# Four-fold unrolling of the counting-sort loops on ScalarE, VectorE and TensorE

A Trainium2 kernel in raw Bass, reviewed for correctness before it was run.

## The reference

~~~python
import numpy as np
import jax
import jax.numpy as jnp
def _softmax(x, axis=-1):
    return jax.nn.softmax(x, axis=axis)
def _gelu(x):
    return jax.nn.gelu(x, approximate=True)
def _silu(x):
    return jax.nn.silu(x)
def _sigmoid(x):
    return jax.nn.sigmoid(x)
def _layernorm(x, axis=-1, eps=1e-05):
    m = jnp.mean(x, axis=axis, keepdims=True)
    v = jnp.var(x, axis=axis, keepdims=True)
    return (x - m) / jnp.sqrt(v + eps)
def _scatter_add(tgt, idx, src, axis=0):
    return tgt.at[idx].add(src)
def _segment_sum(src, seg, n):
    return jax.ops.segment_sum(src, seg, n)
kernel_name = 'mk_gnn_resnorm_d2_gnn_r64_3d7cb6'
def setup_inputs(seed: int=0):
    np.random.seed(seed)
    _w = jnp.asarray
    def _rec_inputs():
        import jax
        import jax.numpy as jnp
        _gk = jax.random.key(seed)
        x = -0.0003713 + 1 * jax.random.normal(jax.random.fold_in(_gk, 1), (50000, 256), jnp.float32)
        src = jax.random.randint(jax.random.fold_in(_gk, 2), (12500,), 0, 50000, jnp.int32)
        dst = jnp.minimum((50000 * jax.random.uniform(jax.random.fold_in(_gk, 3), (12500,)) ** 2.0).astype(jnp.int32), 49999)
        _o = jnp.argsort(dst, stable=True)
        src = src[_o]
        dst = dst[_o]
        edge_attr_128 = -5.16925e-05 + 1.00005 * jax.random.normal(jax.random.fold_in(_gk, 11), (12500, 128), jnp.float32)
        return (x, src, dst, edge_attr_128)
    x, src, dst, edge_attr_128 = _rec_inputs()
    def _L0_gnn_setup():
        import jax, jax.numpy as jnp
        import numpy as np
        N_NODES = 50000
        N_EDGES = 12500
        IN_DIM = 256
        OUT_DIM = 256
        HEADS = 1
        EDGE_DIM = 128
        NEG_SLOPE = 0.01
        key = jax.random.key(seed)
        ks = jax.random.split(key, 8)
        x = jax.random.normal(ks[0], (N_NODES, IN_DIM), dtype=jnp.float32)
        edge_index = jax.random.randint(ks[1], (2, N_EDGES), 0, N_NODES, dtype=jnp.int64)
        edge_attr = jax.random.normal(ks[2], (N_EDGES, EDGE_DIM), dtype=jnp.float32)
        hc = HEADS * OUT_DIM
        Wn = jax.random.normal(ks[3], (hc, IN_DIM), dtype=jnp.float32) / np.sqrt(IN_DIM)
        bn = jnp.zeros((hc,), dtype=jnp.float32)
        We = jax.random.normal(ks[4], (hc, EDGE_DIM), dtype=jnp.float32) / np.sqrt(EDGE_DIM)
        be = jnp.zeros((hc,), dtype=jnp.float32)
        attn = jax.random.normal(ks[5], (1, HEADS, OUT_DIM), dtype=jnp.float32) * np.sqrt(2.0 / (HEADS * OUT_DIM + 1))
        return {'x': x, 'edge_index': edge_index, 'edge_attr': edge_attr, 'Wn': Wn, 'bn': bn, 'We': We, 'be': be, 'attn': attn}
    _L0_gnn_all = _L0_gnn_setup()
    _L0_gnn_in = {k: v for k, v in _L0_gnn_all.items() if k in ('Wn', 'bn', 'We', 'be', 'attn')}
    del _L0_gnn_all
    def _L1_gnn_setup():
        import jax, jax.numpy as jnp
        import numpy as np
        N, E, D_IN, D_OUT = (50000, 25000, 256, 256)
        key = jax.random.key(seed)
        k1, k2, k3, k4, k5, k6 = jax.random.split(key, 6)
        x = jax.random.normal(k1, (N, D_IN), dtype=jnp.float32)
        edge_index = jax.random.randint(k2, (2, E), 0, N, dtype=jnp.int64)
        s = 1.0 / np.sqrt(D_IN)
        W1 = jax.random.uniform(k3, (D_OUT, D_IN), minval=-s, maxval=s, dtype=jnp.float32)
        b1 = jax.random.uniform(k4, (D_OUT,), minval=-s, maxval=s, dtype=jnp.float32)
        W2 = jax.random.uniform(k5, (D_OUT, D_IN), minval=-s, maxval=s, dtype=jnp.float32)
        b2 = jax.random.uniform(k6, (D_OUT,), minval=-s, maxval=s, dtype=jnp.float32)
        return {'x': x, 'W1': W1, 'b1': b1, 'W2': W2, 'b2': b2, 'edge_index': edge_index}
    _L1_gnn_all = _L1_gnn_setup()
    _L1_gnn_in = {k: v for k, v in _L1_gnn_all.items() if k in ('W1', 'b1', 'W2', 'b2')}
    del _L1_gnn_all
    return {'x': x, 'src': src, 'dst': dst, 'edge_attr_128': edge_attr_128, 'L0_gnn_Wn': _L0_gnn_in['Wn'], 'L0_gnn_bn': _L0_gnn_in['bn'], 'L0_gnn_We': _L0_gnn_in['We'], 'L0_gnn_be': _L0_gnn_in['be'], 'L0_gnn_attn': _L0_gnn_in['attn'], 'L1_gnn_W1': _L1_gnn_in['W1'], 'L1_gnn_b1': _L1_gnn_in['b1'], 'L1_gnn_W2': _L1_gnn_in['W2'], 'L1_gnn_b2': _L1_gnn_in['b2']}
def reference(x, src, dst, edge_attr_128, L0_gnn_Wn, L0_gnn_bn, L0_gnn_We, L0_gnn_be, L0_gnn_attn, L1_gnn_W1, L1_gnn_b1, L1_gnn_W2, L1_gnn_b2):
    import jax
    import jax.numpy as jnp
    def _L0_gnn_ref(x, edge_index, edge_attr, Wn, bn, We, be, attn):
        import jax, jax.numpy as jnp
        import numpy as np
        N_NODES = 50000
        N_EDGES = 12500
        IN_DIM = 256
        OUT_DIM = 256
        HEADS = 1
        EDGE_DIM = 128
        NEG_SLOPE = 0.01
        N = x.shape[0]
        H, C = (attn.shape[1], attn.shape[2])
        src, dst = (edge_index[0], edge_index[1])
        h = x @ Wn.T + bn
        e = edge_attr @ We.T + be
        xj = h[src].reshape(-1, H, C)
        ee = e.reshape(-1, H, C)
        a = jax.nn.leaky_relu(jnp.sum((xj + ee) * attn, axis=-1), NEG_SLOPE)
        m = jax.ops.segment_max(a, dst, num_segments=N)
        a = jnp.exp(a - m[dst])
        denom = jax.ops.segment_sum(a, dst, num_segments=N)
        a = a / (denom[dst] + 1e-16)
        msg = (xj * a[..., None]).reshape(-1, H * C)
        out = jax.ops.segment_sum(msg, dst, num_segments=N)
        return jax.nn.relu(out)
    def _L1_gnn_ref(x, W1, b1, W2, b2, edge_index):
        import jax, jax.numpy as jnp
        import numpy as np
        N, E, D_IN, D_OUT = (50000, 25000, 256, 256)
        dst = edge_index[0]
        nbr = edge_index[1]
        n = x.shape[0]
        agg = jax.ops.segment_sum(x[nbr], dst, num_segments=n)
        cnt = jax.ops.segment_sum(jnp.ones((nbr.shape[0],), x.dtype), dst, num_segments=n)
        mean = agg / jnp.maximum(cnt, 1.0)[:, None]
        return x @ W1.T + b1 + mean @ W2.T + b2
    edge_index = jnp.stack([src, dst])
    x = _layernorm(x + _L0_gnn_ref(x, edge_index, edge_attr_128, L0_gnn_Wn, L0_gnn_bn, L0_gnn_We, L0_gnn_be, L0_gnn_attn), axis=-1)
    x = _layernorm(x + _L1_gnn_ref(x, L1_gnn_W1, L1_gnn_b1, L1_gnn_W2, L1_gnn_b2, edge_index), axis=-1)
    return x
_drawn_inputs = setup_inputs
def setup_inputs(seed=0):
    import zlib
    import numpy as np
    out = dict(_drawn_inputs(seed))
    spreads = {'L0_gnn_bn': (0.0, 0.267), 'L0_gnn_be': (0.0, 2.0)}
    factors = {}
    for name, (base, spread) in spreads.items():
        noise = np.random.default_rng([zlib.crc32(name.encode()), seed]).standard_normal(out[name].shape)
        drawn = base * np.exp(spread * noise) if base else spread * noise
        out[name] = jnp.asarray(drawn.astype(out[name].dtype))
    for name, factor in factors.items():
        out[name] = (out[name] * factor).astype(out[name].dtype)
    return out
~~~

## The kernel before

This version passed the check below.

Parts that the change does not touch are left out, as marked.

~~~python
from contextlib import ExitStack
import concourse.bass as bass
from concourse import mybir
P = 128
D = 256
DE = 128
GT = 4
LO = 256
XW = D + 1
BIG = 1.0e38
SKIP = 100000.0
EPS = 1e-5
SLOPE = 0.01
TINY = 1e-16
ALU = mybir.AluOpType
ACT = mybir.ActivationFunctionType
F32 = mybir.dt.float32
BF16 = mybir.dt.bfloat16
I32 = mybir.dt.int32
DST, SRC = 0, 1
def wait(eng, sem, value):
    if isinstance(value, int) and value <= 0:
        return
    eng.wait_ge(sem, value)
def steps(eng, n, unroll, head, tail, body):
    lo = -(-head // unroll)
    hi = (n - tail) // unroll
# ... lines 28 to 34 left out
def build(nc, x, src, dst, edge_attr, Wn, bn, We, be, attn, W1, b1, W2, b2, out):
    N = x.shape[0]
    E = src.shape[0]
    T = -(-E // P)
    T = -(-T // GT) * GT
    Q = T // GT
    FT, LT = E // P, E % P
    GN = P * GT
    G = -(-N // GN)
    LP = (N - (G - 1) * GN) // GT
    assert (G - 1) * GN + LP * GT == N and N < 256 * 256 - 1
    PADKEY = float(N)
    HB = -(-(N // LO + 1) // 2)
    assert HB <= P
    EC = 2 * GT
    NEC = FT // EC
    x1_dram = nc.dram_tensor("x1_scratch", [N, D], F32).ap()
    keyrow_dram = [nc.dram_tensor(f"keys_scratch{k}", [T, P], F32).ap() for k in (DST, SRC)]
    order_dram = [nc.dram_tensor(f"order_scratch{k}", [T * P, 3], F32).ap() for k in (DST, SRC)]
    sorted_dram = [nc.dram_tensor(f"sorted_scratch{k}", [T, P], F32).ap() for k in (DST, SRC)]
    with ExitStack() as ctx:
        def sb(name, shape, dt=F32):
            return ctx.enter_context(nc.sbuf_tensor(name, shape, dt))
        def sem(name):
            return ctx.enter_context(nc.semaphore(name))
        def sems(name, n):
            return [sem(f"{name}{i}") for i in range(n)]
        bank = [ctx.enter_context(nc.psum_tensor(f"bank{i}", [P, 512], F32)) for i in range(8)]
        X = sb("X", [P, T, XW])
# ... lines 64 to 158 left out
        s_eau = sem("edge_features_used")
        s_onehot = sems("onehots", 2)
        s_hist = sem("histogram")
        s_rowtot = sem("row_totals")
        s_offs = sem("row_offsets")
        s_base = sem("base_ready")
        s_seed = sem("table_seeded")
        s_kb = [sems(f"key_spread{k}_", 2) for k in (DST, SRC)]
        s_kbu = sems("key_spread_used", 2)
        s_hT = sems("onehot_turned", 2)
# ... lines 169 to 242 left out
        def grp(dram, g, parts=P):
            if isinstance(g, int):
                return dram[g * GN:g * GN + parts * GT].rearrange("(p j) d -> p (j d)", j=GT)
            return dram[0:(G - 1) * GN].rearrange("(g p j) d -> p g (j d)", p=P, j=GT)[:, bass.ds(g, 1), :] \
                .rearrange("p a f -> p (a f)")
        def spread(dram, q):
            v = dram.rearrange("(q j) c -> q (j c)", j=GT)
            return v[bass.ds(q, 1), :].rearrange("a f -> (a f)").partition_broadcast(P)
        def counted(m, u, off, n):
            return m * (4 // n) + (u + off) // n
        def in_range(q, lo, hi):
# ... lines 254 to 262 left out
        def _(sp):
# ... lines 264 to 280 left out
            def features(c, m, u):
                wait_apart(sp, s_eau, EC * (c - 3))
                v = edge_attr[0:NEC * EC * P].rearrange("(c t p) d -> p c t d", p=P, t=EC)
                sp.dma_start(full(xin[u]).rearrange("p (t d) -> p t d", d=DE),
                             v[:, bass.ds(c, 1)].rearrange("p a t d -> p (a t) d")).then_inc(s_ea[u], 16)
            steps(sp, NEC, 4, 4, 0, features)
            c = NEC
            for t in range(NEC * EC, FT + 1):
# ... lines 289 to 292 left out
            for k in (DST, SRC):
                sp.wait_ge(s_keyd, 32)
                def load(q, m, u):
                    wait_apart(sp, s_kbu[k], q - 1)
                    if k == SRC and isinstance(q, int) and q < 2:
                        sp.wait_ge(s_kbu[DST], Q)
                    sp.dma_start(full(kB[u]), spread(keyrow_dram[k], q)).then_inc(s_kb[k][u], 16)
                steps(sp, Q, 2, 2, 0, load)
            sp.wait_ge(s_eau, FT + 1)
            def dense(g, m, u):
# ... lines 303 to 313 left out
                if not isinstance(g, int) or g >= 5:
# ... lines 315 to 317 left out
                    sp.dma_start(grp(out, h, n), full(yout[hu])[0:n]).then_inc(s_yst[hu], 16)
            steps(sp, G + 5, 4, 5, 7, dense)
            sp.wait_ge(s_sortd, 32)
            for k in (DST, SRC):
                def load3(q, m, u):
# ... lines 323 to 326 left out
                    wait_apart(sp, s_sel[k], q - 1)
                    sp.dma_start(full(kB[u]), spread(sorted_dram[k], q)).then_inc(s_kb3[k][u], 16)
                steps(sp, Q, 2, 2, 0, load3)
        @block.gpsimd
        def _(pool):
# ... lines 332 to 339 left out
            g.iota(iota_i[:], pattern=[[1, LO]], base=0, channel_multiplier=0)
            for t in (ident, downshift, firstlast, lastrow, below):
                last = g.memset(t[:], 0.0)
            last = g.memset(above[:], 0.0)
# ... lines 344 to 351 left out
            g.affine_select(out=lastrow[:], in_=lastrow[:], compare_op=ALU.not_equal, fill=1.0, base=1 - P,
                            pattern=[[0, P]], channel_multiplier=1)
            g.affine_select(out=below[:], in_=below[:], compare_op=ALU.is_ge, fill=1.0, base=0,
                            pattern=[[1, P]], channel_multiplier=-1)
            g.affine_select(out=above[:], in_=above[:], compare_op=ALU.is_ge, fill=1.0, base=0,
                            pattern=[[-1, P]], channel_multiplier=1).then_inc(s_const, 1)
            staged = [0, 0, 0]
            def stage(role, idx, h, slot):
                g.tensor_copy(idxs[:, role, slot, :], idx[:, bass.ds(GT * h, GT)]).then_inc(s_idxs[role], 1)
                wait_apart(pool, s_idxs[role], staged[role] + h + 1)
            def at(role, slot, j):
                return bass.IndirectOffsetOnAxis(ap=idxs[:, role, slot, j:j + 1], axis=0)
            def gather(dst_ap, table, where, s):
                g.indirect_dma_start(out=dst_ap, out_offset=None, in_=table, in_offset=where).then_inc(s, 16)
# ... lines 366 to 368 left out
            def scatter_order(k):
# ... lines 370 to 372 left out
                def group(q, m, u):
                    wait_apart(pool, s_scat[k][u], 16 * GT * m)
                    g.tensor_copy(pays[:, u], pay[:, bass.ds(q * GT, GT), :])
                    stage(0, rank_i[k], q, u)
                    for j in range(GT):
                        g.indirect_dma_start(out=order_dram[k], out_offset=at(0, u, j), in_=pays[:, u, j, :],
                                             in_offset=None).then_inc(s_scat[k][u], 16)
                steps(pool, Q, 2, 2, 0, group)
                staged[0] += Q
            scatter_order(DST)
            pool.wait_ge(s_idx, 1)
            pool.wait_ge(s_xones, 1)
            for t in range(T):
                gather(X[:, t, 0:D], x, bass.IndirectOffsetOnAxis(ap=idx_src[DST][:, t:t + 1], axis=0), s_xg)
            scatter_order(SRC)
            pool.wait_ge(s_xg, 16 * T)
# ... lines 389 to 396 left out
            def by_dst(q, m, u):
# ... lines 398 to 409 left out
                if not known or 2 <= q < Q + 2:
# ... lines 411 to 413 left out
                    for j in range(GT):
                        scatter(x1_dram, xin[2 + hu][:, j, :], at(2, hu, j), s_x1sc[hu])
            steps(pool, Q + 3, 4, 4, 4, by_dst)
            staged = [n + Q for n in staged]
            for u in range(2):
# ... lines 419 to 421 left out
            def by_src(q, m, u):
# ... lines 423 to 431 left out
                if not known or 3 <= q < Q + 3:
                    h, hu = q - 3, (u - 3) % 4
                    wait_apart(pool, s_ey[SRC], GT * h + GT)
                    stage(1, idx_out[SRC], h, hu)
                    for j in range(GT):
                        scatter(out, yout[hu][:, j, :], at(1, hu, j), s_ysc[SRC][hu])
            steps(pool, Q + 3, 4, 4, 4, by_src)
            for u in range(4):
                pool.wait_ge(s_ysc[SRC][u], 16 * GT * len(range(u, Q, 4)))
        @block.scalar
        def _(act):
            a = nc.scalar
            def turned_copy(dst_i, src_bank, ready, n_ready, users, copied):
                act.wait_ge(ready, n_ready)
                for s, n in users:
                    wait(act, s, n)
                a.copy(xT[dst_i][:].rearrange("p a b c -> p (a b c)"), src_bank[:, :]).then_inc(copied, 1)
            def root(slot, ready, n, done, rows=P):
                act.wait_ge(ready, n)
                a.activation(std[0:rows, slot, :], mv[0:rows, slot, :, 1], ACT.Sqrt, bias=eps_c[0:rows]).then_inc(done, 1)
            def y_rows(h_par, hu, slot, done, bank_of, rows=P, js=range(GT)):
                for j in js:
                    a.activation(yout[hu][0:rows, j, :], bank_of(j // 2)[0:rows, (j % 2) * D:(j % 2 + 1) * D],
                                 ACT.Identity, bias=nmr[0:rows, slot, j:j + 1],
                                 scale=rstd[0:rows, slot, j:j + 1]).then_inc(done, 1)
            for k in (DST, SRC):
                act.wait_ge(s_keyf, k + 1)
                act.dma_start(keyrow_dram[k], keyrow_f[k][:]).then_inc(s_keyd, 16)
            for k in (DST, SRC):
                act.wait_ge(s_seed, k + 1)
                def table_copy(q, m, u):
                    for j in range(GT):
                        t = q * GT + j
                        wait(act, s_add[k], t)
                        wait(act, s_look[k], t - 1)
                        a.copy(table[j % 2].rearrange("p b c -> p (b c)"), bank[2][0:HB, :]).then_inc(s_tab[k], 1)
                steps(act, Q, 1, 1, 0, table_copy)
            def load_order(k):
                for u in range(2):
                    act.wait_ge(s_scat[k][u], 16 * GT * len(range(u, Q, 2)))
                act.dma_start(ordrow[:], order_dram[k].rearrange("(t p) c -> t p c", p=P)).then_inc(s_ord, 16)
            def store_sorted(k):
                act.wait_ge(s_ordf, k + 1)
                act.dma_start(sorted_dram[k], krow[k][:]).then_inc(s_sortd, 16)
            load_order(DST)
            store_sorted(DST)
            act.wait_ge(s_vu, 1)
            def dense_copy(h, h_par, p):
                turned_copy(2 * h_par + p, bank[p], s_tp, 2 * h + p + 1, [(s_r, 2 * (h - 2) + p + 1)], s_tpc)
            root(0, s_st1, 1, s_sq1)
            root(1, s_st1, 2, s_sq1)
            root(0, s_st1, 3, s_sq1)
            for h in range(2):
                for p in range(2):
                    dense_copy(h, h, p)
            def x_dot(t, par):
                act.wait_ge(s_xprod, t + 1)
                a.activation(junk[:, par, :], junk[:, par, :], ACT.Copy,
                             accum_out=xdot[:, bass.ds(t, 1)]).then_inc(s_xdot, 1)
            def dense(g, m, u, t=None):
                if t is not None:
                    x_dot(t, 0)
                root(2 + u % 2, s_st2, g + 1, s_sq2, parts(g))
                if t is not None:
                    x_dot(t + 1, 1)
                if in_range(g, 0, G - 3):
                    root((u + 1) % 2, s_st1, g + 4, s_sq1, parts(g + 3) if isinstance(g, int) else P)
                act.wait_ge(s_nm2, g + 1)
                wait(act, s_yst[u], 16 * m)
                for p in range(2):
# ... lines 502 to 528 left out
            def by_dst(q, m, u):
# ... lines 530 to 544 left out
                if in_range(q, 3, Q + 3):
                    hu = (u - 3) % 4
                    act.wait_ge(s_enm[DST], q - 2)
                    wait(act, s_ysc[DST][hu], 16 * GT * counted(m, u, -3, 4))
                    y_rows(0, hu, 2 + (u - 3) % 2, s_ey[DST], lambda p: bank[6 + p])
                if in_range(q, 1, Q + 1):
                    root((u - 1) % 2, s_hst2, q, s_hsq)
            steps(act, Q + 3, 4, 8, 4, by_dst)
            for u in range(4):
                act.wait_ge(s_ysc[DST][u], 16 * GT * len(range(u, Q, 4)))
            def by_src(q, m, u):
# ... lines 556 to 567 left out
                if in_range(q, 2, Q + 2):
                    hu = (u - 2) % 4
                    act.wait_ge(s_enm[SRC], q - 1)
                    wait(act, s_ysc[SRC][hu], 16 * GT * counted(m, u, -2, 4))
                    y_rows(0, hu, 2 + u % 2, s_ey[SRC], lambda p: rbank(u % 2, p))
            steps(act, Q + 2, 4, 8, 3, by_src)
        @block.vector
        def _(dve):
# ... lines 576 to 581 left out
            def ts(o, i, s1, s2, o0, o1=None):
                return v.tensor_scalar(o, i, s1, s2, o0, o1) if o1 is not None else v.tensor_scalar(o, i, s1, s2, o0)
            def stt(o, i0, s, i1, o0, o1, **kw):
                return v.scalar_tensor_tensor(out=o, in0=i0, scalar=s, in1=i1, op0=o0, op1=o1, **kw)
            dve.wait_ge(s_const, 3)
# ... lines 587 to 592 left out
            for i in range(3):
# ... lines 594 to 597 left out
                else:
                    for b in range(2):
                        then(stt(bias_sel[:, b, :], bias_up[:, b, :], ident[0:3, i:i + 1], bias_sel[:, b, :],
                                 ALU.mult, ALU.add))
                then(v.tensor_tensor(bias_rest, bias_rest, bias_up, ALU.subtract))
# ... lines 603 to 618 left out
            for k in (DST, SRC):
                dve.wait_ge(s_keyt, k + 1)
                v.tensor_copy(pay[:, :, k], bank[6 + k][:, 0:T])
                then(v.tensor_copy(key_i[:], bank[6 + k][:, 0:T]))
                v.tensor_single_scalar(dig_i[:, 0, :], key_i[:], LO - 1, ALU.bitwise_and)
                then(v.tensor_single_scalar(dig_i[:, 1, :], key_i[:], LO.bit_length() - 1, ALU.arith_shift_right))
                ins = v.tensor_copy(dig_f[k][:], dig_i[:])
                if k == SRC:
                    ins.then_inc(s_dconst, 1)
            then(v.memset(pay[:, FT:T, 2], 0.0))
            def feature_dot(buf, i, t, rows=P):
                f = full(buf)[0:rows, i * DE:(i + 1) * DE]
                stt(f, f, 1.0, u_b[0:rows], ALU.mult, ALU.mult,
                    accum_out=pay[0:rows, bass.ds(t, 1), 2]).then_inc(s_eau, 1)
            def features(c, m, u):
                dve.wait_ge(s_ea[u], 16 * (m + 1))
                for i in range(EC):
                    feature_dot(xin[u], i, c * EC + i)
            steps(dve, NEC, 4, 0, 0, features)
            for c, t in enumerate(range(NEC * EC, FT + 1), start=NEC):
                dve.wait_ge(s_ea[c % 4], 16 * (c // 4 + 1))
                feature_dot(xin[c % 4], 0, t, P if t < FT else LT)
            def sort(k):
                if k == SRC:
                    dve.wait_ge(s_add[DST], T)
                def onehots(q, m, u):
                    for j in range(GT):
                        t = q * GT + j
                        ts(onehot_lo[:, bass.ds(t, 1), :].rearrange("p a c -> p (a c)"), iota16[:],
                           dig_f[k][:, 0, bass.ds(t, 1)], None, ALU.is_equal)
                        ins = ts(onehot_hi[:, bass.ds(t, 1), :].rearrange("p a c -> p (a c)"), iota16[:, 0:2 * HB],
                                 dig_f[k][:, 1, bass.ds(t, 1)], None, ALU.is_equal)
                    ins.then_inc(s_onehot[k], 1)
                steps(dve, Q, 1, 0, 0, onehots)
                dve.wait_ge(s_hist, k + 1)
                for b in range(2):
                    ins = v.tensor_tensor_scan(scanned[:, b, :], zero16[0:HB, 0:LO], bank[0][0:HB, b * LO:(b + 1) * LO],
                                               0.0, ALU.add, ALU.add)
                ins.then_inc(s_rowtot, 1)
                dve.wait_ge(s_offs, k + 1)
                then(v.tensor_copy(offs[:], bank[1][0:HB, 0:2]))
                for b in range(2):
                    ins = stt(base[:, b, :], scanned[:, b, :], offs[:, b:b + 1], bank[0][0:HB, b * LO:(b + 1) * LO],
                              ALU.add, ALU.subtract)
                ins.then_inc(s_base, 1)
                def lookup(t, par):
                    dve.wait_ge(s_look[k], t + 1)
                    stt(bank[5 + par][:, 0:LO], iota_f[:], dig_f[k][:, 0, bass.ds(t, 1)], bank[5 + par][:, 0:LO],
                        ALU.is_equal, ALU.mult, accum_out=found[:, bass.ds(t, 1)]).then_inc(s_found[k], 1)
                def tiles(q, m, u):
                    for j in range(GT):
                        t = q * GT + j
                        dve.wait_ge(s_hT[k], t + 1)
                        wait(dve, s_look[k], t - 1)
                        v.tensor_copy(onehotT[j % 2], bank[3 + j % 2][0:HB, 0:P].bitcast(BF16)
                                      .rearrange("p (b c) -> p b c", b=2)).then_inc(s_hTc[k], 1)
                        if j == 0:
                            dve.wait_ge(s_kb[k][u], 16 * (m + 1))
                        ins = stt(kB[u][:, j, :], kB[u][:, j, :], pay[:, bass.ds(t, 1), k], below[:],
                                  ALU.is_equal, ALU.mult, accum_out=earlier[:, bass.ds(t, 1)])
                        if j == GT - 1:
                            ins.then_inc(s_kbu[k], 1)
                        if not (isinstance(t, int) and t == 0):
                            lookup(t - 1, (j - 1) % 2)
                steps(dve, Q, 2, 2, 0, tiles)
                lookup(T - 1, (T - 1) % 2)
                dve.wait_ge(s_found[k], T)
                v.tensor_tensor(rank_i[k][:], earlier[:], found[:], ALU.add).then_inc(s_rank, 1)
            def ordered(k):
                own, other = (idx_dst, idx_src) if k == DST else (idx_src, idx_dst)
                dve.wait_ge(s_ord, 16 * (k + 1))
                v.tensor_copy(krow[k][:], ordrow[:, :, k])
                if k == DST:
                    v.tensor_copy(ealrow[:], ordrow[:, :, 2])
                v.tensor_copy(tmp_r[:], ordrow[:, :, 1 - k]).then_inc(s_ordf, 1)
                dve.wait_ge(s_ordt, k + 1)
                v.memset(keyc[k][:, T:T + 1], PADKEY + 1)
                v.memset(prevk[k][:, 0:1], -1.0)
                ts(own[k][:], bank[0][:, 0:T], N - 1.0, None, ALU.min)
                ts(other[k][:], bank[1][:, 0:T], N - 1.0, None, ALU.min)
                v.tensor_copy(keyc[k][:, 0:T], bank[0][:, 0:T]).then_inc(s_keyc, 1)
                dve.wait_ge(s_next, k + 1)
                v.tensor_copy(prevk[k][:, 1:T + 1], bank[3][:, 0:T])
                then(v.tensor_tensor(idx_tmp[:], keyc[k][:, 0:T], bank[2][:, 0:T], ALU.is_equal))
                stt(idx_out[k][:], idx_tmp[:], SKIP, keyc[k][:, 0:T], ALU.mult, ALU.add).then_inc(s_idx, 1)
            dve.wait_ge(s_dconst, 4)
            sort(DST)
            sort(SRC)
            dve.wait_ge(s_add[SRC], T)
            v.memset(X[:, :, D:XW].rearrange("p t c -> p (t c)"), 1.0).then_inc(s_xones, 1)
            ordered(DST)
            def moments(slot, src_of, rows, h):
                for j in range(GT):
                    ins = v.bn_stats(stats[0:rows, slot, j, :], src_of(j))
                ins.then_inc(s_m[slot], 1)
                wait_apart(dve, s_m[slot], h)
                for j in range(GT):
                    ins = v.bn_aggr(mv[0:rows, slot, j, :], stats[0:rows, slot, j, :])
# ... lines 717 to 721 left out
            def scales(slot, rows):
                return stt(nmr[0:rows, slot, :], mv[0:rows, slot, :, 0], -1.0, rstd[0:rows, slot, :], ALU.mult, ALU.mult)
            def normalise(buf, slot, rows, ready):
                for j in range(GT):
                    ts(buf[0:rows, j, :], buf[0:rows, j, :], mv[0:rows, slot, j, 0:1], rstd[0:rows, slot, j:j + 1],
                       ALU.subtract, ALU.mult).then_inc(ready, 1)
            def stats_x(g, m, u, off, js):
                n = parts(g)
                if js[0] == 0:
                    dve.wait_ge(s_xin[(u + off) % 4], 16 * (counted(m, u, off, 4) + 1))
                for j in js:
                    ins = v.bn_stats(stats[0:n, (u + off) % 2, j, :], xin[(u + off) % 4][0:n, j, :])
# ... lines 734 to 744 left out
            def norm_x(g, m, u, off):
                dve.wait_ge(s_rc[(u + off) % 2], counted(m, u, off, 2) + 1)
                normalise(xin[(u + off) % 4], (u + off) % 2, parts(g), s_x1)
            for h in range(3):
# ... lines 749 to 755 left out
            def dense(g, m, u):
                n, slot = parts(g), 2 + u % 2
                turns = counted(m, u, 0, 2) + 1
                more2, more3 = in_range(g, 0, G - 2), in_range(g, 0, G - 3)
                for j in range(GT):
# ... lines 761 to 776 left out
                if more3:
                    moments_of((u + 3) % 2, parts(g + 3), counted(m, u, 3, 2) + 1, s_st1)
                dve.wait_ge(s_rc[slot], turns)
                scales(slot, n).then_inc(s_nm2, 1)
            steps(dve, G, 4, 4, 6, dense)
            n_m = [G // 2 + (i % 2 < G % 2) for i in range(4)]
            dve.wait_ge(s_xdotT, 1)
            then(stt(logit[:], bank[0][0:T, 0:P], c0[0:T], ealrow[:], ALU.add, ALU.add))
            then(stt(logit[:], logit[:], SLOPE, logit[:], ALU.mult, ALU.max))
            v.memset(pen[:, 0:1], 0.0)
            v.memset(pen[:, P:P + 1], 0.0)
# ... lines 788 to 808 left out
            for i, part in enumerate((fwd, bwd)):
                then(ts(tmp_r[:], kr[:], ccol[:, 2 + i:3 + i], None, ALU.is_equal))
                then(ts(tmp_r[:], tmp_r[:], 1.0, BIG, ALU.subtract, ALU.mult))
                then(stt(part[:], tmp_r[:], ccol[:, i:i + 1], part[:], ALU.add, ALU.max))
            then(v.tensor_tensor(fwd[:], fwd[:], bwd[:], ALU.max))
            v.tensor_tensor(logit[:], logit[:], fwd[:], ALU.subtract).then_inc(s_expin, 1)
# ... lines 815 to 818 left out
            def select(k, q, m, u, off):
                par = (u + off) % 2
                dve.wait_ge(s_kb3[k][par], 16 * (counted(m, u, off, 2) + 1))
                wait(dve, s_agg[k], GT * (q - 1))
                for j in range(GT):
                    t = q * GT + j
                    if k == DST:
                        ts(sel[par][:, j, :], kB[par][:, j, :], keyc[k][:, bass.ds(t, 1)], weight[:, bass.ds(t, 1)],
                           ALU.is_equal, ALU.mult)
                    else:
                        ts(sel[par][:, j, :], kB[par][:, j, :], keyc[k][:, bass.ds(t, 1)], None, ALU.is_equal)
                    ins = ts(csel[par][:, j, :], kB[par][:, j, :], prevk[k][:, bass.ds(t, 1)], lastrow[:, 0:1],
                             ALU.is_equal, ALU.mult)
                ins.then_inc(s_sel[k], 1)
# ... lines 833 to 845 left out
            def y_stats(k, h, m, u, off, bank_of):
                slot = 2 + (u + off) % 2
                dve.wait_ge(s_er[k], 2 * h + 2)
                moments(slot, lambda j: bank_of(j // 2)[:, (j % 2) * D:(j % 2 + 1) * D], P,
                        n_m[slot] + counted(m, u, off, 2) + 1).then_inc(s_est[k], 1)
                dve.wait_ge(s_esq[k], h + 1)
                invert(slot, P, n_m[slot] + counted(m, u, off, 2) + 1)
                scales(slot, P).then_inc(s_enm[k], 1)
            dve.wait_ge(s_kb3[DST][0], 16)
            select(DST, 0, 0, 0, 0)
            def by_dst(q, m, u):
# ... lines 857 to 860 left out
                if in_range(q, 1, Q + 1):
                    h, par = q - 1, (u - 1) % 2
                    x1 = xin[2 + par]
                    dve.wait_ge(s_xd[par], 16 * GT * (counted(m, u, -1, 2) + 1))
                    wait(dve, s_x1sc[par], 16 * GT * counted(m, u, -1, 2))
                    wait(dve, s_tc[DST], 2 * (h - 1))
                    for j in range(GT):
                        if j % 2 == 0:
                            dve.wait_ge(s_h, 2 * h + j // 2 + 1)
                        stt(x1[:, j, :], bank[4 + j // 2][:, (j % 2) * D:(j % 2 + 1) * D], 0.0, xin[par][:, j, :],
                            ALU.max, ALU.add).then_inc(s_hst, 1)
                    dve.wait_ge(s_hst, GT * h + GT)
                    moments(par, lambda j: x1[:, j, :], P, n_m[par] + counted(m, u, -1, 2) + 1).then_inc(s_hst2, 1)
                if in_range(q, 0, Q):
                    scale(DST, q, u)
                if in_range(q, 1, Q + 1):
                    dve.wait_ge(s_hsq, q)
                    invert(par, P, n_m[par] + counted(m, u, -1, 2) + 1)
                    normalise(x1, par, P, s_ex1)
            steps(dve, Q + 3, 4, 4, 4, by_dst)
            n_m = [n + Q // 2 + (i % 2 < Q % 2) for i, n in enumerate(n_m)]
            dve.wait_ge(s_kb3[SRC][0], 16)
            select(SRC, 0, 0, 0, 0)
            def by_src(q, m, u):
# ... lines 885 to 888 left out
                if in_range(q, 0, Q):
                    scale(SRC, q, u)
            steps(dve, Q + 2, 4, 4, 3, by_src)
        @block.tensor
        def _(pe):
# ... lines 894 to 897 left out
            for w in range(3):
                for b in range(2):
                    for kb in range(2):
                        ins = tr(bank[w][:, kb * D + b * P:kb * D + (b + 1) * P],
                                 xin[w][:, b, kb * P:(kb + 1) * P], ident[:])
                ins.then_inc(s_wt, 1)
            pe.wait_ge(s_dconst, 1)
            for b in range(2):
                mm(bank[3][:, 0:D], attn_b[:, b, :], xin[0][:, b, :], start=b == 0, stop=b == 1)
            for b in range(2):
                mm(bank[4][:, 0:DE], attn_b[:, b, :], yout[0][:, 0, b * DE:(b + 1) * DE], start=b == 0, stop=b == 1)
            for b in range(2):
                ins = mm(bank[5][:, 0:1], attn_b[:, b, :], bsum[:, b:b + 1], start=b == 0, stop=b == 1)
            ins.then_inc(s_vu, 1)
            for k in (DST, SRC):
                pe.wait_ge(s_keyf, k + 1)
                tr(bank[6 + k][:, 0:T], keyrow_f[k][:], ident[0:T, 0:T]).then_inc(s_keyt, 1)
            pe.wait_ge(s_dconst, 4)
            def zeros(o, **kw):
                return mm(o, zero16[:, 0:HB], zero16[:], skip_group_check=True, **kw)
            def count_tile(o, t):
                for b in range(2):
                    ins = mm(o[:, b * LO:(b + 1) * LO],
                             onehot_hi[:, bass.ds(t, 1), b * HB:(b + 1) * HB].rearrange("p a c -> p (a c)"),
                             onehot_lo[:, bass.ds(t, 1), :].rearrange("p a c -> p (a c)"),
                             start=False, stop=False, skip_group_check=True)
                return ins
            def sort(k):
                zeros(bank[0][0:HB, :], start=True, stop=False)
                def count(q, m, u):
                    pe.wait_ge(s_onehot[k], q + 1)
                    for j in range(GT):
                        count_tile(bank[0][0:HB, :], q * GT + j)
                steps(pe, Q, 1, 0, 0, count)
                zeros(bank[0][0:HB, :], start=False, stop=True).then_inc(s_hist, 1)
                pe.wait_ge(s_rowtot, k + 1)
                tot = scanned[:, :, LO - 1:LO].rearrange("p b c -> p (b c)")
                mm(bank[1][0:HB, 0:2], above[0:HB, 0:HB], tot, start=True, stop=False, skip_group_check=True)
                mm(bank[1][0:HB, 1:2], ones[0:HB, 0:HB], tot[:, 0:1], start=False, stop=True,
                   skip_group_check=True).then_inc(s_offs, 1)
                pe.wait_ge(s_base, k + 1)
                mm(bank[2][0:HB, :], ident[0:HB, 0:HB], base.rearrange("p b c -> p (b c)"), start=True, stop=False,
                   skip_group_check=True).then_inc(s_seed, 1)
                def turn(t, par):
                    wait(pe, s_hTc[k], t - 1)
                    o = bank[3 + par][0:HB, 0:P].bitcast(BF16)
                    for b in range(2):
                        ins = tr(o[:, b * P:(b + 1) * P],
                                 onehot_hi[:, bass.ds(t, 1), b * HB:(b + 1) * HB].rearrange("p a c -> p (a c)"),
                                 ident16[:])
                    ins.then_inc(s_hT[k], 1)
                def tiles(q, m, u):
                    for j in range(GT):
                        t = q * GT + j
                        if not isinstance(t, int) or t + 1 < T:
                            turn(t + 1, (j + 1) % 2)
                        pe.wait_ge(s_tab[k], t + 1)
                        count_tile(bank[2][0:HB, :], t).then_inc(s_add[k], 1)
                        pe.wait_ge(s_hTc[k], t + 1)
                        wait(pe, s_found[k], t - 1)
                        for b in range(2):
                            ins = mm(bank[5 + j % 2][:, 0:LO], onehotT[j % 2][:, b, :], table[j % 2][:, b, :],
                                     start=b == 0, stop=b == 1)
                        ins.then_inc(s_look[k], 1)
                turn(0, 0)
                steps(pe, Q, 1, 1, 1, tiles)
                zeros(bank[2][0:HB, :], start=False, stop=True)
            def ordered(k):
                pe.wait_ge(s_ordf, k + 1)
                tr(bank[0][:, 0:T], krow[k][:], ident[0:T, 0:T])
                tr(bank[1][:, 0:T], tmp_r[:], ident[0:T, 0:T]).then_inc(s_ordt, 1)
                pe.wait_ge(s_keyc, k + 1)
                mm(bank[2][:, 0:T], downshift[:], keyc[k][:, 0:T], start=True, stop=False)
                mm(bank[2][:, 0:T], firstlast[:], keyc[k][:, 1:T + 1], start=False, stop=True)
                mm(bank[3][:, 0:T], lastrow[:], keyc[k][:, 0:T], start=True, stop=True).then_inc(s_next, 1)
            sort(DST)
            sort(SRC)
            ordered(DST)
            pe.wait_ge(s_idx, 1)
            pe.wait_ge(s_found[SRC], T)
            def turn_pair(o, buf, p, n=P):
                for jj in range(2):
                    for c in range(2):
                        at = (2 * jj + c) * P
                        ins = tr(o[:, at:at + n], buf[0:n, 2 * p + jj, c * P:(c + 1) * P], ident[0:n, 0:n])
                return ins
            def products(o, terms, bias, n=P):
                for jj in range(2):
                    to = o[0:n, jj * D:(jj + 1) * D]
                    mm(to, ones16[:, 0:n], bias16[:, bias, :], start=True, stop=False)
                    for i, (buf, w) in enumerate(terms):
                        for c in range(2):
                            ins = mm(to, buf[:, jj, c, 0:n], w[:, c, :], start=False,
                                     stop=i == len(terms) - 1 and c == 1)
                return ins
            def turn(h, hu, p):
                pe.wait_ge(s_x1, GT * h + 2 * p + 2)
                wait(pe, s_tpc, 2 * (h - 1) + p + 1)
                turn_pair(bank[p], xin[hu], p, parts(h)).then_inc(s_tp, 1)
# ... lines 997 to 1002 left out
            def dense(g, m, u):
# ... lines 1004 to 1007 left out
                product(g, u % 2, 1)
            steps(pe, G, 4, 4, 6, dense)
            pe.wait_ge(s_xdot, T)
            pe.wait_ge(s_tpc, 2 * G)
# ... lines 1012 to 1024 left out
            def aggregate(k, q, m, u, j):
# ... lines 1026 to 1031 left out
                wait(pe, s_raw[k], t - 1)
                rows = X[:, bass.ds(t, 1), :].rearrange("p a c -> p (a c)") if k == DST else X[:, GT * u + j, :]
                ins = mm(o, sel[u % 2][:, j, :], rows, start=True, stop=first)
                if not first:
# ... lines 1036 to 1047 left out
            def by_dst(q, m, u):
# ... lines 1049 to 1086 left out
                prod_c(1)
            steps(pe, Q + 3, 4, 4, 4, by_dst)
            pe.wait_ge(s_tcc[DST], 2 * Q)
            pe.wait_ge(s_ey[DST], GT * Q)
            def by_src(q, m, u):
                def turn_x(p):
                    if in_range(q, 1, Q + 1):
                        h = q - 1
                        pe.wait_ge(s_xs[(u - 1) % 4], 16 * GT * (counted(m, u, -1, 4) + 1))
                        wait(pe, s_tcc[SRC], 2 * h + p)
                        turn_pair(bank[1], xin[(u - 1) % 4], p).then_inc(s_tc[SRC], 1)
# ... lines 1098 to 1104 left out
                if in_range(q, 1, Q + 1):
                    h = q - 1
                    for p in range(2):
# ... lines 1108 to 1110 left out
                        products(rbank((u - 1) % 2, p), [(xT[p], w2T), (xT[2 + p], w1T)], 1).then_inc(s_er[SRC], 1)
            steps(pe, Q + 2, 4, 4, 3, by_src)
INPUTS = ["x", "src", "dst", "edge_attr_128", "L0_gnn_Wn", "L0_gnn_bn", "L0_gnn_We", "L0_gnn_be", "L0_gnn_attn",
          "L1_gnn_W1", "L1_gnn_b1", "L1_gnn_W2", "L1_gnn_b2"]
def kernel(**inputs):
# ... lines 1116 to 1120 left out
    for name in INPUTS:
        a = np.ascontiguousarray(inputs[name])
        arrays[f"in_{name}"] = a
        args.append(nc.dram_tensor(f"in_{name}", a.shape, mybir.dt.from_np(a.dtype), kind="ExternalInput").ap())
    out = nc.dram_tensor("out_rows", inputs["x"].shape, F32, kind="ExternalOutput").ap()
# ... lines 1126 to 1129 left out
~~~

## The change

The two sorts, by destination and by source, run as hardware loops over Q = 25 groups of GT = 4 tiles, with one or two groups per trip. The change puts four groups in each trip for the one-hot builds, the histogram matmuls, the running-table copies and the rank tiles, so that each engine pays fewer loop branches. The VectorE tile loop used its unroll index to pick one of two key buffers and their semaphores, so it now takes that index modulo two and gets the completion count from `counted(m, u, 0, 2)`.

~~~diff
--- before.py
+++ after.py
@@ -464,9 +464,9 @@
                         t = q * GT + j
                         wait(act, s_add[k], t)
                         wait(act, s_look[k], t - 1)
                         a.copy(table[j % 2].rearrange("p b c -> p (b c)"), bank[2][0:HB, :]).then_inc(s_tab[k], 1)
-                steps(act, Q, 1, 1, 0, table_copy)
+                steps(act, Q, 4, 1, 0, table_copy)
             def load_order(k):
                 for u in range(2):
                     act.wait_ge(s_scat[k][u], 16 * GT * len(range(u, Q, 2)))
                 act.dma_start(ordrow[:], order_dram[k].rearrange("(t p) c -> t p c", p=P)).then_inc(s_ord, 16)
@@ -648,9 +648,9 @@
                            dig_f[k][:, 0, bass.ds(t, 1)], None, ALU.is_equal)
                         ins = ts(onehot_hi[:, bass.ds(t, 1), :].rearrange("p a c -> p (a c)"), iota16[:, 0:2 * HB],
                                  dig_f[k][:, 1, bass.ds(t, 1)], None, ALU.is_equal)
                     ins.then_inc(s_onehot[k], 1)
-                steps(dve, Q, 1, 0, 0, onehots)
+                steps(dve, Q, 4, 0, 0, onehots)
                 dve.wait_ge(s_hist, k + 1)
                 for b in range(2):
                     ins = v.tensor_tensor_scan(scanned[:, b, :], zero16[0:HB, 0:LO], bank[0][0:HB, b * LO:(b + 1) * LO],
                                                0.0, ALU.add, ALU.add)
@@ -672,16 +672,16 @@
                         wait(dve, s_look[k], t - 1)
                         v.tensor_copy(onehotT[j % 2], bank[3 + j % 2][0:HB, 0:P].bitcast(BF16)
                                       .rearrange("p (b c) -> p b c", b=2)).then_inc(s_hTc[k], 1)
                         if j == 0:
-                            dve.wait_ge(s_kb[k][u], 16 * (m + 1))
-                        ins = stt(kB[u][:, j, :], kB[u][:, j, :], pay[:, bass.ds(t, 1), k], below[:],
+                            dve.wait_ge(s_kb[k][u % 2], 16 * (counted(m, u, 0, 2) + 1))
+                        ins = stt(kB[u % 2][:, j, :], kB[u % 2][:, j, :], pay[:, bass.ds(t, 1), k], below[:],
                                   ALU.is_equal, ALU.mult, accum_out=earlier[:, bass.ds(t, 1)])
                         if j == GT - 1:
                             ins.then_inc(s_kbu[k], 1)
                         if not (isinstance(t, int) and t == 0):
                             lookup(t - 1, (j - 1) % 2)
-                steps(dve, Q, 2, 2, 0, tiles)
+                steps(dve, Q, 4, 2, 0, tiles)
                 lookup(T - 1, (T - 1) % 2)
                 dve.wait_ge(s_found[k], T)
                 v.tensor_tensor(rank_i[k][:], earlier[:], found[:], ALU.add).then_inc(s_rank, 1)
             def ordered(k):
@@ -927,9 +927,9 @@
                 def count(q, m, u):
                     pe.wait_ge(s_onehot[k], q + 1)
                     for j in range(GT):
                         count_tile(bank[0][0:HB, :], q * GT + j)
-                steps(pe, Q, 1, 0, 0, count)
+                steps(pe, Q, 4, 0, 0, count)
                 zeros(bank[0][0:HB, :], start=False, stop=True).then_inc(s_hist, 1)
                 pe.wait_ge(s_rowtot, k + 1)
                 tot = scanned[:, :, LO - 1:LO].rearrange("p b c -> p (b c)")
                 mm(bank[1][0:HB, 0:2], above[0:HB, 0:HB], tot, start=True, stop=False, skip_group_check=True)
@@ -959,9 +959,9 @@
                             ins = mm(bank[5 + j % 2][:, 0:LO], onehotT[j % 2][:, b, :], table[j % 2][:, b, :],
                                      start=b == 0, stop=b == 1)
                         ins.then_inc(s_look[k], 1)
                 turn(0, 0)
-                steps(pe, Q, 1, 1, 1, tiles)
+                steps(pe, Q, 4, 1, 1, tiles)
                 zeros(bank[2][0:HB, :], start=False, stop=True)
             def ordered(k):
                 pe.wait_ge(s_ordf, k + 1)
                 tr(bank[0][:, 0:T], krow[k][:], ident[0:T, 0:T])
~~~

## The check

The check is the build for the chip, then a run in the instruction-level simulator with its race detector on. The run must end, and the outputs must be finite and agree with the reference within bounds. The ways it can end:

A. it passes
B. a data race: two accesses to the same memory (SBUF, PSUM or DRAM) that nothing orders, a PSUM bank conflict among them
C. a semaphore race: a wait that different increments can meet, or an increment or clear that is not ordered with a wait and can change what the wait sees
D. deadlock or hang: instructions wait on each other for ever, whether the build finds the cycle, the simulator stops, or the run times out
E. NaN or inf turns up in an output or on the way
F. wrong values: finite, but they differ from the reference by more than the check allows
G. a read of memory that was never written or still holds another tile's data, or an access out of bounds
H. the build refuses the kernel: no space, an operand or instruction that the hardware rules do not allow, or a check of the builder such as low-precision accumulation
I. the chip stops the program with an error

## The review, before the run

**Sizes.** E = 12500 gives 98 tiles, which `T = -(-T // GT) * GT` rounds to T = 100, so Q = 25. N = 50000 gives HB = 98.

**Trip coverage.** `steps` computes `lo = -(-head // unroll)` and `hi = (n - tail) // unroll`; the rest of its body is not shown.
- `table_copy` (4, 1, 0) has lo = 1, hi = 6: groups 0–3 static, 4–23 in the loop, 24 static.
- `onehots` and `count` (4, 0, 0) have lo = 0, hi = 6: 0–23 in the loop, 24 static.
- VectorE `tiles` (4, 2, 0) and TensorE `tiles` (4, 1, 1) have lo = 1, hi = 6, with the same split as `table_copy`.
- Each group runs once. VectorE's `dense` loop already uses unroll 4 with a static remainder and calls `counted(m, u, ...)`, so a remainder with m = q // 4 and u = q % 4 is an established path.

**Key buffers kB, the only index that changed.** SP fills `kB[u]` under its own unroll of 2, so the buffer is q % 2 and the fill is number q // 2 + 1 on `s_kb[k][u]`.
- VectorE now waits `s_kb[k][u % 2]` for `16 * (counted(m, u, 0, 2) + 1)`. `counted` returns `m * (4 // n) + (u + off) // n` = 2m + u // 2, which is q // 2 for q = 4m + u, and u % 2 equals q % 2.
- Numbers: q = 2 waits for 32 on buffer 0, q = 3 for 32 on buffer 1, q = 7 for 64 on buffer 1, and q = 24 for 208 on buffer 0. Buffer 0 receives 13 fills, 13 × 16 = 208.
- The statement `stt(kB[u % 2][:, j, :], kB[u % 2][:, j, :], ...)` uses the same index for both operands. No raw `u` is left in the body, so there is no out-of-range index.
- Reuse is held by `wait_apart(sp, s_kbu[k], q - 1)`. `s_kbu` still rises once per group, at j == GT - 1. Fill q therefore follows use q − 2, and at most one fill per semaphore is in flight.

**Parity of the other double buffers.** `table[j % 2]`, `onehotT[j % 2]`, `bank[3 + par]` and `bank[5 + par]` go by j. With GT even, j % 2 equals t % 2 for any unroll.
- `table`: ScalarE waits `s_look` at t − 1, so look-ups through t − 2 are done before the overwrite.
- `bank[2]`: ScalarE reads after `s_add` reaches t. TensorE adds tile t only after `s_tab` reaches t + 1.
- `bank[3 + par]`: turn t waits `s_hTc` at t − 1.
- `bank[5 + par]`: TensorE waits `s_found` at t − 1.
- `onehotT`: VectorE waits `s_look` at t − 1.
- All these waits carry absolute t, so a static trip and a loop trip give the same order.

**Edges.** TensorE's last group is static, so `if not isinstance(t, int) or t + 1 < T` skips turn(100) at t = 99. The largest t in a loop is 95, so turn reaches 96 there, inside T. VectorE skips the look-up only at t = 0, and the final `lookup(T - 1, (T - 1) % 2)` stands. Waits at zero or below occur only in static trips, where `wait` drops them.

**Increment totals.** `s_onehot` reaches 25, and `s_add`, `s_tab`, `s_look`, `s_hTc` and `s_found` reach 100. Later waits such as `dve.wait_ge(s_add[DST], T)` still match. Instruction order on each engine is unchanged, so no new wait cycle arises.

**Static addressing.** Group 24 now calls `bass.ds(t, 1)` with an integer in `onehots` and `count`. The static `tiles` trips already did this on `onehot_lo`, `onehot_hi` and `dig_f`.

**Numerics and initialisation.** The same operations run in the same order on the same data. The start flags of the accumulating `bank[0]` and `bank[2]`, and the seed of `bank[2]`, lie outside the changed loops.

**Least trust: loop body size.** A VectorE `tiles` trip now holds 16 tiles with about four dynamic operands each, roughly 64, plus computed wait values. A TensorE trip holds about 96. If address registers stayed live across a body, the build could run out. The kernel that passed already unrolls `features` to 4 × 8 = 32 dynamic outputs, and `select` uses three dynamic scalars per j inside a four-group trip, 48 in all. That suggests registers are recycled, though no shown line proves it.

Chances: A 0.90, B 0.02, C 0.01, D 0.02, E 0.005, F 0.01, G 0.005, H 0.025, I 0.005.

Forecast: A

## The result

The version passed the check.

## Which parts matter

Each of these was run through the same check:

- the change without its part at lines 468 to 468 (from `steps(act, Q, 1, 1, 0, table_copy)`) of the kernel before: passed the check
- the change without its part at lines 652 to 652 (from `steps(dve, Q, 1, 0, 0, onehots)`) of the kernel before: passed the check
- the change without its part at lines 676 to 677 (from `dve.wait_ge(s_kb[k][u], 16 * (m + 1))`) of the kernel before: was refused by the build ("IndexError: list index out of range /   line 705, in _: sort(DST) /   line 683, in sort: steps(dve, Q, 4, 2, 0, tiles)")

## Why

The change alters how many groups each hardware loop trip holds. It does not alter the order in which an engine issues its groups. The review's split with Q = 25 accounts for each group once: the head-1 and head-2 loops leave groups 0–3 and 24 static, and the head-0 loops leave only group 24 static. The body of `steps` is not printed, so m = q // 4 and u = q % 4 are read from how other bodies use them.

**Key buffers.** This is the only place where the body used `u` to choose storage. SP still fills with an unroll of 2, so group q lands in buffer q % 2 as fill q // 2 + 1 of that buffer's semaphore. VectorE now waits with
`dve.wait_ge(s_kb[k][u % 2], 16 * (counted(m, u, 0, 2) + 1))`.
For q = 4m + u, `counted` gives 2m + u // 2, which is q // 2. Group 2 waits for 32 on buffer 0, and group 24 waits for 208, the thirteenth fill. Reuse is held by `wait_apart(sp, s_kbu[k], q - 1)`, whose semaphore still rises once per group.

The run that leaves out lines 676 to 677 decides that this part is needed. It was refused with "IndexError: list index out of range", inside `steps(dve, Q, 4, 2, 0, tiles)`. `s_kb` holds two semaphores per sort, and `s_kb[k][u]` comes before `kB[u]` in the body. Under the u = q % 4 reading, static group 2 is the first to index past the end. The message does not name the list.

A subtler slip would keep `16 * (m + 1)` beside `u % 2`. Group 2 would then wait for 16 on buffer 0, a value that the fill of group 0 already meets. VectorE could read `kB[0]` before its second fill, while it still held the product that `stt` wrote in place. Not run.

**The other double buffers.** `table[j % 2]`, `onehotT[j % 2]`, `bank[3 + par]` and `bank[5 + par]` follow j. GT is 4, so j % 2 equals t % 2 at any unroll. Their waits count tiles: `wait(act, s_look[k], t - 1)`, `wait(pe, s_hTc[k], t - 1)` and `wait(pe, s_found[k], t - 1)`. None depends on trip length.

Two passing runs bear on the counts. In one, `table_copy` stays at unroll 1 while TensorE and VectorE run at 4. In the other, `onehots` stays at 1 while `count` runs at 4; those two meet through the group count `s_onehot`, not through these buffers. In both runs the engines meet through counts, and their unrolls did not have to match.

**Edges.** In VectorE `tiles`, tile 0 must be static so that `if not (isinstance(t, int) and t == 0)` can drop the look-up of tile −1; a head of 2 gives lo = 1. With a head of 0, tile 0 would enter the loop and that look-up would be emitted. Not run. In TensorE `tiles`, the tail of 1 mattered at unroll 1. At unroll 4 with Q = 25, `hi` is 6 with a tail of 0 or 1, so group 24 is static either way and `t + 1 < T` drops turn(100).

**Build limits.** The complete change built, so the longer bodies fit whatever registers the builder has.

**Not settled.** No run shows the remaining unrolls reverted one at a time, and nothing printed shows that the change saves time.

## On a chip

The ordering between engines traced above rests on semaphore counts in the code, and those would order the engines on a chip too. The Trainium skill (DMA: Bandwidth & Descriptors) warns that two DMAs in flight on one semaphore can meet a wait early; here `wait_apart(sp, s_kbu[k], q - 1)` keeps one fill in flight per semaphore. Whether the longer loop bodies run faster on a chip is not shown.

## The review in hindsight

The forecast was right. The step that decided it was recomputing buffer and fill number from q: "2m + u // 2, which is q // 2", checked with groups 2, 3, 7 and 24. The remark "No raw `u` is left in the body, so there is no out-of-range index" names the hazard that the build reported once that part was left out.

The review then saw that the other double buffers go by j and that the waits it listed for them carry absolute t. The two passing runs with one unroll left at 1 agree with that.

Its least trusted place was loop body size and address registers. It argued that only by comparison with `features` and `select`, and said that no shown line proves it. The successful build closed it.

## What to carry to other kernels

When an unroll factor changes, look in the body for each use of the unroll index and the trip number, both as a buffer index and inside a semaphore value. Rewrite the two together and check a few groups with numbers: here the index left unchanged was refused by the build with an IndexError. Here the two-deep buffers chosen by j, with GT even, and the waits written in absolute tile numbers needed no edit, and in two runs above engines that meet through such counts passed with different unrolls. Check as well which groups the new unroll leaves static, since guards such as `t == 0` and `t + 1 < T` act only there.
